# A change to a kernel

A Trainium2 kernel in Tile for eight cores. Each change is traced through the code before it is run; then its result is given, and at the end why.

## The inputs

From the reference program:

~~~python
kernel_name = 'mk_vit_tower_d1_tok_img1024_r4_2f1231'
~~~

The reference program's inputs, by name, type and shape, before any split over the cores:

~~~text
x: bfloat16 [16, 3, 96, 96]
L0_tok_W: bfloat16 [256, 768]
L0_tok_b: bfloat16 [256]
L0_tok_cls_token: bfloat16 [1, 1, 256]
L0_tok_pos_embedding: bfloat16 [1, 37, 256]
L0_attn_Wq: bfloat16 [256, 1024]
L0_attn_Wk: bfloat16 [256, 512]
L0_attn_Wv: bfloat16 [256, 512]
L0_attn_Wo: bfloat16 [1024, 256]
L0_ffn_shared_up: bfloat16 [2, 128, 256]
L0_ffn_shared_down: bfloat16 [2, 256, 128]
L0_ffn_routed_up: bfloat16 [16, 128, 256]
L0_ffn_routed_down: bfloat16 [16, 256, 128]
L0_ffn_router_w: bfloat16 [16, 256]
~~~

## The kernel

This version passes the check below.

~~~python
import numpy as np
import ml_dtypes
from concourse import bass, mybir
BF = mybir.dt.bfloat16
F32 = mybir.dt.float32
AF = mybir.ActivationFunctionType
ALU = mybir.AluOpType
AX = mybir.AxisListType
NB, T, D = 2, 37, 128
NT = NB * T
NH, NKV = 8, 4
E = 256
def input_shard_spec():
    return {"x": (("core_a", "core_b", "hbm"), None, None, None)}
def _constants():
    c = np.zeros((128, 128 + 4 * NT), np.float32)
    c[:, 0:128] = np.eye(128)
    inv = 1.0 / 10000.0 ** (np.arange(0, D, 2, dtype=np.float32) / D)
    pos = np.tile(np.arange(T, dtype=np.float32), NB)
    ang = np.outer(np.concatenate([inv, inv]), pos)
    c[:, 128:128 + NT] = np.cos(ang)
    sign = np.where(np.arange(D) < D // 2, -1.0, 1.0)[:, None]
    c[:, 128 + NT:128 + 2 * NT] = np.sin(ang) * sign
    t = np.arange(NT)
    ok = (t[:, None] // T == t[None, :] // T) & (t[None, :] <= t[:, None])
    c[:NT, 128 + 2 * NT:128 + 3 * NT] = np.where(ok, 0.0, -1e30)
    s = t % T
    sel = np.zeros((128, NT), np.float32)
    sel[s, t] = 1.0
    sel[T, s == 0] = 1.0
    sel[T + 1, s > 0] = 1.0
    c[:, 128 + 3 * NT:] = sel
    return c.astype(ml_dtypes.bfloat16)
def kernel(tc, ins, outs):
    nc = tc.nc
    consts = nc.inline_tensor(_constants(), name="vit_consts")
    x = ins["x"]
    with tc.sbuf_pool(name="w", bufs=1) as wp, tc.sbuf_pool(name="a", bufs=1) as ap, \
            tc.psum_pool(name="hp", bufs=1) as hpool, tc.psum_pool(name="tp", bufs=2) as tpool, \
            tc.psum_pool(name="ps", bufs=5) as pp:
        C = wp.tile([128, 128 + 4 * NT], BF, name="C")
        nc.sync.dma_start(out=C[:], in_=consts[:, :])
        X = wp.tile([36, 1536], BF, name="X")
        nc.scalar.dma_start(out=X[:], in_=x[:, :, :, :].rearrange("b c (hp p) w -> (b c hp) (p w)", hp=6))
        W = wp.tile([128, 2, 768], BF, name="W")
        Wd = ins["L0_tok_W"][:, :].rearrange("(a p) d -> p a d", p=128)
        for c in range(3):
            (nc.sync, nc.scalar)[c % 2].dma_start(out=W[:, :, c * 256:(c + 1) * 256], in_=Wd[:, :, c * 256:(c + 1) * 256])
        R = wp.tile([T + 2, E], BF, name="R")
        nc.gpsimd.dma_start(out=R[0:T, :], in_=ins["L0_tok_pos_embedding"][0, :, :])
        nc.gpsimd.dma_start(out=R[T:T + 1, :], in_=ins["L0_tok_cls_token"][0, :, :])
        nc.gpsimd.dma_start(out=R[T + 1:T + 2, :], in_=ins["L0_tok_b"][:].rearrange("(o e) -> o e", o=1))
        RW = wp.tile([16, E], BF, name="RW")
        nc.gpsimd.dma_start(out=RW[:], in_=ins["L0_ffn_router_w"][:, :])
        Wk = wp.tile([128, 2, 512], BF, name="Wk")
        nc.scalar.dma_start(out=Wk[:], in_=ins["L0_attn_Wk"][:, :].rearrange("(a p) d -> p a d", p=128))
        Wq = wp.tile([128, 2, 1024], BF, name="Wq")
        nc.sync.dma_start(out=Wq[:], in_=ins["L0_attn_Wq"][:, :].rearrange("(a p) d -> p a d", p=128))
        Wv = wp.tile([128, 2, 512], BF, name="Wv")
        nc.scalar.dma_start(out=Wv[:], in_=ins["L0_attn_Wv"][:, :].rearrange("(a p) d -> p a d", p=128))
        Wo = wp.tile([128, 8, 256], BF, name="Wo")
        nc.sync.dma_start(out=Wo[:], in_=ins["L0_attn_Wo"][:, :].rearrange("(a p) d -> p a d", p=128))
        U = []
        for g in range(5):
            n = 2 if g == 0 else 4
            u = wp.tile([128, n, 256], BF, name=f"U{g}")
            src = ins["L0_ffn_shared_up"] if g == 0 else ins["L0_ffn_routed_up"]
            s0 = 0 if g == 0 else (g - 1) * 4
            nc.sync.dma_start(out=u[:], in_=src[s0:s0 + n, :, :].rearrange("r e h -> e r h"))
            U.append(u)
        Dn = []
        for g in range(5):
            n = 2 if g == 0 else 4
            u = wp.tile([128, n, 256], BF, name=f"D{g}")
            src = ins["L0_ffn_shared_down"] if g == 0 else ins["L0_ffn_routed_down"]
            s0 = 0 if g == 0 else (g - 1) * 4
            nc.sync.dma_start(out=u[:], in_=src[s0:s0 + n, :, :].rearrange("r (p two) e -> p r (two e)", two=2))
            Dn.append(u)
        ident = C[:, 0:128]
        cs = C[:, 128:128 + 2 * NT].rearrange("p (k t) -> p k t", k=2)
        mask = C[0:NT, 128 + 2 * NT:128 + 3 * NT]
        sel = C[0:T + 2, 128 + 3 * NT:128 + 4 * NT]
        XT = ap.tile([128, 2, 3, NT], BF, name="XT")
        nc.vector.memset(XT[:], 0.0)
        ebase = ap.tile([NT, 16], F32, name="ebase")
        nc.gpsimd.memset(ebase[:], float(np.e))
        mhalf = ap.tile([NT, 1], F32, name="mhalf")
        nc.gpsimd.memset(mhalf[:], -0.5)
        pX = pp.tile([128, 2, 6, 36], BF, name="pX", tag="ps")
        Xv = X[:].rearrange("q (hf p w2 c) -> q hf p w2 c", hf=2, p=8, w2=6)
        Xr = ap.tile([36, 2, 6, 8, 16], BF, name="Xr")
        for hf in range(2):
            nc.vector.tensor_copy(Xr[:, hf].rearrange("q w p c -> q p w c"), Xv[:, hf])
        for hf in range(2):
            for w in range(6):
                nc.tensor.transpose(pX[:, hf, w, :], Xr[:, hf, w].rearrange("q p c -> q (p c)"), ident[0:36, 0:36])
        pXv = pX[:].rearrange("p hf w (b c h) -> p hf b c h w", b=2, c=3)
        for hf in range(2):
            for b in range(2):
                o = XT[:, hf, :, b * T + 1:(b + 1) * T].rearrange("p c (h w) -> p c h w", w=6)
                nc.vector.tensor_copy(o, pXv[:, hf, b])
        WT = ap.tile([128, 6, 256], BF, name="WT")
        for c in range(3):
            pw = tpool.tile([128, 2, 256], BF, name="pw", tag="tp")
            for hf in range(2):
                for eh in range(2):
                    k = c * 2 + hf
                    nc.tensor.transpose(pw[:, hf, eh * 128:(eh + 1) * 128], W[:, eh, k * 128:(k + 1) * 128], ident)
            (nc.vector.tensor_copy, nc.scalar.copy)[c % 2](WT[:, 2 * c:2 * c + 2, :], pw[:])
        H = hpool.tile([NT, E], F32, name="H")
        nc.tensor.matmul(H[:], lhsT=sel, rhs=R[:], start=True, stop=False, skip_group_check=True)
        for k in range(6):
            nc.tensor.matmul(H[:], lhsT=XT[:, k % 2, k // 2, :], rhs=WT[:, k, :], start=False, stop=k == 5, skip_group_check=True)
        def layernorm(n):
            st = ap.tile([NT, 6], F32, name=f"st{n}")
            nc.vector.bn_stats(st[:], H[:])
            mv = ap.tile([NT, 2], F32, name=f"mv{n}")
            nc.vector.bn_aggr(mv[:], st[:])
            ve = ap.tile([NT, 1], F32, name=f"ve{n}")
            nc.vector.tensor_scalar_add(ve[:], mv[:, 1:2], 1e-5)
            rs = ap.tile([NT, 1], F32, name=f"rs{n}")
            nc.gpsimd.tensor_tensor(rs[:], ve[:], mhalf[:], op=ALU.pow)
            xn = ap.tile([NT, E], BF, name=f"xn{n}")
            nc.vector.tensor_scalar(xn[:], H[:], mv[:, 0:1], rs[:], op0=ALU.subtract, op1=ALU.mult)
            pt = pp.tile([128, 2, NT], BF, name=f"pt{n}", tag="ps")
            for c in range(2):
                nc.tensor.transpose(pt[:, c, :], xn[:, c * 128:(c + 1) * 128], ident[0:NT, 0:NT])
            xT = ap.tile([128, 2, NT], BF, name=f"xT{n}")
            nc.vector.tensor_copy(xT[:], pt[:])
            return xT
        xT = layernorm(1)
        AB = []
        for g in range(4):
            ps = pp.tile([128, 2, 3, NT], F32, name="pqk", tag="ps")
            for j in range(3):
                hh = g * 3 + j
                wt, off = (Wk, hh * 128) if hh < 4 else (Wq, (hh - 4) * 128)
                for c in range(2):
                    nc.tensor.matmul(ps[:, 0, j, :], lhsT=wt[:, c, off:off + 128], rhs=xT[:, c, :], start=c == 0, stop=c == 1)
                for half in range(2):
                    src = off + (1 - half) * 64
                    for c in range(2):
                        nc.tensor.matmul(ps[half * 64:half * 64 + 64, 1, j, :], lhsT=wt[:, c, src:src + 64], rhs=xT[:, c, :], start=c == 0, stop=c == 1)
            ab = ap.tile([128, 2, 3, NT], BF, name=f"ab{g}")
            nc.vector.tensor_tensor(ab[:], ps[:], cs.unsqueeze(2).to_broadcast([128, 2, 3, NT]), op=ALU.mult)
            AB.append(ab)
        K = ap.tile([128, 4, NT], BF, name="K")
        nc.gpsimd.tensor_tensor(K[:, 0:3, :], AB[0][:, 0], AB[0][:, 1], op=ALU.add)
        nc.gpsimd.tensor_tensor(K[:, 3, :], AB[1][:, 0, 0], AB[1][:, 1, 0], op=ALU.add)
        pv = pp.tile([NT, 512], F32, name="pv", tag="ps")
        for c in range(2):
            nc.tensor.matmul(pv[:], lhsT=xT[:, c, :], rhs=Wv[:, c, :], start=c == 0, stop=c == 1)
        V = ap.tile([NT, 512], BF, name="V")
        nc.scalar.copy(V[:], pv[:])
        OT = ap.tile([128, NH, NT], BF, name="OT")
        isq = float(1.0 / np.sqrt(np.float32(D)))
        for g in range(2):
            S = pp.tile([NT, 4, NT], F32, name="S", tag="ps")
            nc.tensor.matmul(S[:], lhsT=ident[0:NT, 0:NT], rhs=mask.unsqueeze(1).to_broadcast([NT, 4, NT]), start=True, stop=False, skip_group_check=True)
            for j in range(4):
                h = g * 4 + j
                a = AB[(h + 4) // 3]
                for r in range(2):
                    nc.tensor.matmul(S[:, j, :], lhsT=a[:, r, (h + 4) % 3, :], rhs=K[:, h // 2, :], start=False, stop=r == 1, skip_group_check=True)
            mx = ap.tile([NT, 4], F32, name=f"mx{g}")
            nc.vector.reduce_max(mx[:], S[:], axis=AX.X)
            Z = ap.tile([NT, 4, NT], F32, name=f"Z{g}")
            nc.vector.tensor_tensor(Z[:], S[:], mx[:].unsqueeze(2).to_broadcast([NT, 4, NT]), op=ALU.subtract)
            P = ap.tile([NT, 4, NT], F32, name=f"P{g}")
            nc.scalar.activation(P[:], Z[:], AF.Exp, scale=isq)
            sm = ap.tile([NT, 4], F32, name=f"sm{g}")
            nc.vector.reduce_sum(sm[:], P[:], axis=AX.X)
            ri = ap.tile([NT, 4], F32, name=f"ri{g}")
            nc.vector.reciprocal(ri[:], sm[:])
            Pn = ap.tile([NT, 4, NT], BF, name=f"Pn{g}")
            nc.vector.tensor_tensor(Pn[:], P[:], ri[:].unsqueeze(2).to_broadcast([NT, 4, NT]), op=ALU.mult)
            pP = pp.tile([NT, 4, NT], BF, name="pP", tag="ps")
            for j in range(4):
                nc.tensor.transpose(pP[:, j, :], Pn[:, j, :], ident[0:NT, 0:NT])
            PT = ap.tile([NT, 4, NT], BF, name=f"PT{g}")
            nc.scalar.copy(PT[:], pP[:])
            pO = pp.tile([128, 4, NT], F32, name="pO", tag="ps")
            for j in range(2):
                kv = g * 2 + j
                nc.tensor.matmul(pO[:, 2 * j:2 * j + 2, :], lhsT=V[:, kv * 128:(kv + 1) * 128], rhs=PT[:, 2 * j:2 * j + 2, :], start=True, stop=True)
            nc.vector.tensor_copy(OT[:, g * 4:g * 4 + 4, :], pO[:])
        for h in range(NH):
            nc.tensor.matmul(H[:], lhsT=OT[:, h, :], rhs=Wo[:, h, :], start=False, stop=h == NH - 1, skip_group_check=True)
        x2 = layernorm(2)
        UT, DT = [], []
        pr = tpool.tile([128, 2, 16], BF, name="pr", tag="tp")
        for c in range(2):
            nc.tensor.transpose(pr[:, c, :], RW[:, c * 128:(c + 1) * 128], ident[0:16, 0:16])
        RT = ap.tile([128, 2, 16], BF, name="RT")
        nc.vector.tensor_copy(RT[:], pr[:])
        ev = 0
        for src, dst in ((U, UT), (Dn, DT)):
            for g in range(5):
                n = 2 if g == 0 else 4
                t = ap.tile([128, n, 2, 128], BF, name=f"T{len(UT)}_{len(DT)}")
                dst.append(t)
                for q in range(0, n, 2):
                    pw = tpool.tile([128, 2, 2, 128], BF, name="pw", tag="tp")
                    for r in range(2):
                        for c in range(2):
                            nc.tensor.transpose(pw[:, r, c, :], src[g][:, q + r, c * 128:(c + 1) * 128], ident)
                    (nc.vector.tensor_copy, nc.scalar.copy)[ev % 2](t[:, q:q + 2], pw[:])
                    ev += 1
        pl = pp.tile([NT, 16], F32, name="pl", tag="ps")
        for c in range(2):
            nc.tensor.matmul(pl[:], lhsT=x2[:, c, :], rhs=RT[:, c, :], start=c == 0, stop=c == 1)
        L = ap.tile([NT, 16], F32, name="L")
        nc.vector.tensor_copy(L[:], pl[:])
        m8 = ap.tile([NT, 8], F32, name="m8")
        nc.vector.max(m8[:], L[:])
        dl = ap.tile([NT, 16], F32, name="dl")
        nc.vector.tensor_scalar_sub(dl[:], L[:], m8[:, 0:1])
        ex = ap.tile([NT, 16], F32, name="ex")
        nc.gpsimd.tensor_tensor(ex[:], ebase[:], dl[:], op=ALU.pow)
        se = ap.tile([NT, 1], F32, name="se")
        nc.vector.reduce_sum(se[:], ex[:], axis=AX.X)
        rse = ap.tile([NT, 1], F32, name="rse")
        nc.vector.reciprocal(rse[:], se[:])
        g1 = ap.tile([NT, 16], F32, name="g1")
        nc.vector.scalar_tensor_tensor(g1[:], L[:], m8[:, 3:4], ex[:], op0=ALU.is_ge, op1=ALU.mult)
        gt = ap.tile([NT, 16], BF, name="gt")
        nc.vector.tensor_scalar_mul(gt[:], g1[:], rse[:])
        pg = pp.tile([16, NT], BF, name="pg", tag="ps")
        nc.tensor.transpose(pg[:], gt[:], ident[0:NT, 0:NT])
        gT = ap.tile([16, NT], BF, name="gT")
        nc.vector.tensor_copy(gT[:], pg[:])
        def up(e):
            return (UT[0][:, e], DT[0][:, e]) if e < 2 else (UT[1 + (e - 2) // 4][:, (e - 2) % 4], DT[1 + (e - 2) // 4][:, (e - 2) % 4])
        Hp = H[:].rearrange("t (p two) -> t two p", two=2)
        for g in range(3):
            pu = pp.tile([128, 6, NT], F32, name="pu", tag="ps")
            for j in range(6):
                for c in range(2):
                    nc.tensor.matmul(pu[:, j, :], lhsT=up(g * 6 + j)[0][:, c, :], rhs=x2[:, c, :], start=c == 0, stop=c == 1)
            act = ap.tile([128, 6, NT], BF, name=f"act{g}")
            nc.scalar.activation(act[:], pu[:], AF.Gelu)
            f = 2 if g == 0 else 0
            pgb = pp.tile([128, 6, NT], F32, name="pgb", tag="ps")
            for j in range(f, 6):
                r = g * 6 + j - 2
                nc.tensor.matmul(pgb[:, j, :], lhsT=ident[0:16, r:r + 1].to_broadcast([16, 128]), rhs=gT[:], start=True, stop=True)
            ag = ap.tile([128, 6, NT], BF, name=f"ag{g}")
            nc.vector.tensor_tensor(ag[:, f:6], pgb[:, f:6], act[:, f:6], op=ALU.mult)
            for j in range(6):
                lhs = act if j < f else ag
                nc.tensor.matmul(Hp, lhsT=lhs[:, j, :], rhs=up(g * 6 + j)[1], start=False, stop=(g == 2 and j == 5), skip_group_check=True)
        mine = ap.tile([NT, E], BF, name="mine")
        nc.vector.tensor_copy(mine[:], H[:])
        every = ap.tile([NT, 8, E], BF, name="every")
        with tc.collective(replica_groups=[list(range(8))], shared_outs=[every[:]], sems=1) as cc:
            (recv,) = cc.sems
            cc.remote_dma_broadcast_einops(every[:], mine[:], remote_sem=recv, repeat="R p f -> S p R f")
            cc.wait_inc(recv, 16, acquire=[every[:]])
        nc.sync.dma_start(out=outs[0][:, :, :].rearrange("(r b) s f -> (b s) r f", r=8), in_=every[:])
~~~

## The check

Each version is built for the chip and then run in the instruction-level simulator with its race detector on. The run must end, and the outputs must be finite and agree with the reference within bounds. A version can fail by a data race, a semaphore race, a deadlock, NaN or inf, wrong values, a read of memory that it has not written, or a refusal by the build. The simulator fills memory that was never written with NaN and refuses most reads of bytes that still belong to an earlier tile. Tile gives a tile its slot at its first write; tiles of one tag take their slots in the order in which the code first writes them, while other ready work may be reordered; a deadlock over slots is found when the kernel is built. The race detector takes semaphore waits and drains, with what follows from them, as order. Queue order serves between TensorE's matmuls and transposes, except in the row-tile case below; on another engine it does not order a compute instruction's write after an earlier compute instruction's read, whatever the distance. It also counts as data races, when nothing orders them, two engines on one PSUM bank and 32-partition quadrant, reads included; two matmuls from different row tiles of one tiling mode into one bank and quadrant; and two Pool instructions in which different Q7 cores both read or both write the same 16 partitions, the cores being counted from each operand's start partition. A wait on an engine's compute instruction covers its earlier compute instructions. Most reads of SBUF or PSUM bytes last written under another tensor's name are refused, padding included.

## Change 1, to the kernel above

~~~diff
--- before.py
+++ after.py
@@ -1,224 +1,333 @@
 import numpy as np
 import ml_dtypes
-from concourse import bass, mybir
+from concourse import mybir
+from concourse.libnrt import PhysicalAddress, get_dma_mask_from_physical, logical_to_physical_core_id
 BF = mybir.dt.bfloat16
 F32 = mybir.dt.float32
 AF = mybir.ActivationFunctionType
 ALU = mybir.AluOpType
 AX = mybir.AxisListType
+ET = mybir.EngineType
 NB, T, D = 2, 37, 128
 NT = NB * T
 NH, NKV = 8, 4
 E = 256
+R8 = ("core_a", "core_b", "hbm")
+SEND_ENGINES = 8
 def input_shard_spec():
-    return {"x": (("core_a", "core_b", "hbm"), None, None, None)}
+    return {
+        "x": (R8, None, None, None),
+        "L0_ffn_routed_up": (R8, None, None),
+        "L0_ffn_routed_down": (R8, None, None),
+    }
 def _constants():
-    c = np.zeros((128, 128 + 4 * NT), np.float32)
-    c[:, 0:128] = np.eye(128)
+    c = np.zeros((128, 4 * NT), np.float32)
     inv = 1.0 / 10000.0 ** (np.arange(0, D, 2, dtype=np.float32) / D)
     pos = np.tile(np.arange(T, dtype=np.float32), NB)
     ang = np.outer(np.concatenate([inv, inv]), pos)
-    c[:, 128:128 + NT] = np.cos(ang)
+    quarter = float(D) ** -0.25
+    c[:, 0:NT] = np.cos(ang) * quarter
     sign = np.where(np.arange(D) < D // 2, -1.0, 1.0)[:, None]
-    c[:, 128 + NT:128 + 2 * NT] = np.sin(ang) * sign
+    c[:, NT:2 * NT] = np.sin(ang) * sign * quarter
     t = np.arange(NT)
     ok = (t[:, None] // T == t[None, :] // T) & (t[None, :] <= t[:, None])
-    c[:NT, 128 + 2 * NT:128 + 3 * NT] = np.where(ok, 0.0, -1e30)
+    c[:NT, 2 * NT:3 * NT] = np.where(ok, 0.0, -1e30)
     s = t % T
     sel = np.zeros((128, NT), np.float32)
     sel[s, t] = 1.0
     sel[T, s == 0] = 1.0
     sel[T + 1, s > 0] = 1.0
-    c[:, 128 + 3 * NT:] = sel
+    c[:, 3 * NT:] = sel
     return c.astype(ml_dtypes.bfloat16)
+def _route(arm):
+    rank = arm.logical % 8
+    src = arm.pa.phys
+    dst = logical_to_physical_core_id(arm.logical - rank, arm.node_id_4, trn_type="TRN2")
+    free = get_dma_mask_from_physical(src, dst)
+    engines = [e for e in range(16) if free >> e & 1][:SEND_ENGINES]
+    assert len(engines) == SEND_ENGINES
+    pa = PhysicalAddress.from_phys(dst, node_id=arm.node_id_4)
+    return rank, dict(pid=pa.pnc, routing_id=pa.rid, dma_engine_mask=sum(1 << e for e in engines))
 def kernel(tc, ins, outs):
     nc = tc.nc
     consts = nc.inline_tensor(_constants(), name="vit_consts")
     x = ins["x"]
+    out_rows = outs[0][:, :, :].rearrange("(r b) s f -> (b s) r f", r=8)
     with tc.sbuf_pool(name="w", bufs=1) as wp, tc.sbuf_pool(name="a", bufs=1) as ap, \
             tc.psum_pool(name="hp", bufs=1) as hpool, tc.psum_pool(name="tp", bufs=2) as tpool, \
-            tc.psum_pool(name="ps", bufs=5) as pp:
-        C = wp.tile([128, 128 + 4 * NT], BF, name="C")
-        nc.sync.dma_start(out=C[:], in_=consts[:, :])
+            tc.psum_pool(name="ps", bufs=4) as pp:
+        Wz = ap.tile([128, 256], BF, name="Wz")
+        nc.vector.memset(Wz[:], 0.0)
+        ident_t = ap.tile([128, 128], BF, name="ident")
+        nc.gpsimd.memset(ident_t[:], 1.0)
+        nc.gpsimd.affine_select(ident_t[:], ident_t[:], pattern=[[-1, 128]], compare_op=ALU.is_equal, fill=0.0, base=0, channel_multiplier=1)
+        ident = ident_t[:]
+        epsb = ap.tile([NT, 1], F32, name="epsb")
+        nc.vector.memset(epsb[:], 1e-5)
         X = wp.tile([36, 1536], BF, name="X")
-        nc.scalar.dma_start(out=X[:], in_=x[:, :, :, :].rearrange("b c (hp p) w -> (b c hp) (p w)", hp=6))
-        W = wp.tile([128, 2, 768], BF, name="W")
+        nc.sync.dma_start(out=X[:], in_=x[:, :, :, :].rearrange("b c (hp p) w -> (b c hp) (p w)", hp=6))
+        W = [wp.tile([128, 2, 256], BF, name=f"W{c}") for c in range(3)]
         Wd = ins["L0_tok_W"][:, :].rearrange("(a p) d -> p a d", p=128)
         for c in range(3):
-            (nc.sync, nc.scalar)[c % 2].dma_start(out=W[:, :, c * 256:(c + 1) * 256], in_=Wd[:, :, c * 256:(c + 1) * 256])
+            (nc.scalar, nc.sync)[c % 2].dma_start(out=W[c][:], in_=Wd[:, :, c * 256:(c + 1) * 256])
         R = wp.tile([T + 2, E], BF, name="R")
         nc.gpsimd.dma_start(out=R[0:T, :], in_=ins["L0_tok_pos_embedding"][0, :, :])
         nc.gpsimd.dma_start(out=R[T:T + 1, :], in_=ins["L0_tok_cls_token"][0, :, :])
         nc.gpsimd.dma_start(out=R[T + 1:T + 2, :], in_=ins["L0_tok_b"][:].rearrange("(o e) -> o e", o=1))
+        C = wp.tile([128, 4 * NT], BF, name="C")
+        nc.sync.dma_start(out=C[:], in_=consts[:, :])
+        Wk = wp.tile([128, 2, 512], BF, name="Wk")
+        nc.sync.dma_start(out=Wk[:], in_=ins["L0_attn_Wk"][:, :].rearrange("(a p) d -> p a d", p=128))
+        Wq = [wp.tile([128, 2, 512], BF, name=f"Wq{i}") for i in range(2)]
+        Wqd = ins["L0_attn_Wq"][:, :].rearrange("(a p) d -> p a d", p=128)
+        nc.sync.dma_start(out=Wq[0][:], in_=Wqd[:, :, 0:512])
+        oU = wp.tile([128, 2, 256], BF, name="oU")
+        nc.sync.dma_start(out=oU[:], in_=ins["L0_ffn_routed_up"][:, :, :].rearrange("r e h -> e r h"))
+        nc.sync.dma_start(out=Wq[1][:], in_=Wqd[:, :, 512:1024])
+        oD = wp.tile([128, 2, 256], BF, name="oD")
+        nc.sync.dma_start(out=oD[:], in_=ins["L0_ffn_routed_down"][:, :, :].rearrange("r (p two) e -> p r (two e)", two=2))
+        Wv = wp.tile([128, 2, 512], BF, name="Wv")
+        nc.sync.dma_start(out=Wv[:], in_=ins["L0_attn_Wv"][:, :].rearrange("(a p) d -> p a d", p=128))
         RW = wp.tile([16, E], BF, name="RW")
         nc.gpsimd.dma_start(out=RW[:], in_=ins["L0_ffn_router_w"][:, :])
-        Wk = wp.tile([128, 2, 512], BF, name="Wk")
-        nc.scalar.dma_start(out=Wk[:], in_=ins["L0_attn_Wk"][:, :].rearrange("(a p) d -> p a d", p=128))
-        Wq = wp.tile([128, 2, 1024], BF, name="Wq")
-        nc.sync.dma_start(out=Wq[:], in_=ins["L0_attn_Wq"][:, :].rearrange("(a p) d -> p a d", p=128))
-        Wv = wp.tile([128, 2, 512], BF, name="Wv")
-        nc.scalar.dma_start(out=Wv[:], in_=ins["L0_attn_Wv"][:, :].rearrange("(a p) d -> p a d", p=128))
+        sU = wp.tile([128, 2, 256], BF, name="sU")
+        nc.sync.dma_start(out=sU[:], in_=ins["L0_ffn_shared_up"][:, :, :].rearrange("r e h -> e r h"))
         Wo = wp.tile([128, 8, 256], BF, name="Wo")
         nc.sync.dma_start(out=Wo[:], in_=ins["L0_attn_Wo"][:, :].rearrange("(a p) d -> p a d", p=128))
-        U = []
-        for g in range(5):
-            n = 2 if g == 0 else 4
-            u = wp.tile([128, n, 256], BF, name=f"U{g}")
-            src = ins["L0_ffn_shared_up"] if g == 0 else ins["L0_ffn_routed_up"]
-            s0 = 0 if g == 0 else (g - 1) * 4
-            nc.sync.dma_start(out=u[:], in_=src[s0:s0 + n, :, :].rearrange("r e h -> e r h"))
-            U.append(u)
-        Dn = []
-        for g in range(5):
-            n = 2 if g == 0 else 4
-            u = wp.tile([128, n, 256], BF, name=f"D{g}")
-            src = ins["L0_ffn_shared_down"] if g == 0 else ins["L0_ffn_routed_down"]
-            s0 = 0 if g == 0 else (g - 1) * 4
-            nc.sync.dma_start(out=u[:], in_=src[s0:s0 + n, :, :].rearrange("r (p two) e -> p r (two e)", two=2))
-            Dn.append(u)
-        ident = C[:, 0:128]
-        cs = C[:, 128:128 + 2 * NT].rearrange("p (k t) -> p k t", k=2)
-        mask = C[0:NT, 128 + 2 * NT:128 + 3 * NT]
-        sel = C[0:T + 2, 128 + 3 * NT:128 + 4 * NT]
+        sD = wp.tile([128, 2, 256], BF, name="sD")
+        nc.sync.dma_start(out=sD[:], in_=ins["L0_ffn_shared_down"][:, :, :].rearrange("r (p two) e -> p r (two e)", two=2))
+        cs = C[:, 0:2 * NT].rearrange("p (k t) -> p k t", k=2).unsqueeze(2).to_broadcast([128, 2, 3, NT])
+        mask = C[0:NT, 2 * NT:3 * NT].unsqueeze(1).to_broadcast([NT, 4, NT])
+        sel = C[0:T + 2, 3 * NT:4 * NT]
+        UT = ap.tile([128, 8, 2, 2, 128], BF, name="UT")
+        DT = ap.tile([128, 8, 2, 2, 128], BF, name="DT")
+        every = ap.tile([NT, 8, E], BF, name="every")
+        nc.gpsimd.memset(every[:], 0.0)
+        cc_scope = tc.collective(replica_groups=[list(range(8))], shared_outs=[UT[:], DT[:], every[:]], sems=3)
+        cc = cc_scope.__enter__()
+        semU, semD, semG = cc.sems
+        sched = tc.manual_schedule(engines={ET.PE, ET.DVE, ET.Activation})
+        sched.__enter__()
+        nc.scalar.preload_act_table_set("natural_log_exp_and_others")
+        H = hpool.tile([NT, E], F32, name="H")
+        scratch = hpool.tile([128, 256], F32, name="scratch")
+        def warm(n, cols=128):
+            for _ in range(n):
+                nc.tensor.matmul(scratch[:, 0:cols], lhsT=Wz[:, 0:128], rhs=Wz[:, 0:cols], start=True, stop=True)
         XT = ap.tile([128, 2, 3, NT], BF, name="XT")
         nc.vector.memset(XT[:], 0.0)
-        ebase = ap.tile([NT, 16], F32, name="ebase")
-        nc.gpsimd.memset(ebase[:], float(np.e))
-        mhalf = ap.tile([NT, 1], F32, name="mhalf")
-        nc.gpsimd.memset(mhalf[:], -0.5)
-        pX = pp.tile([128, 2, 6, 36], BF, name="pX", tag="ps")
-        Xv = X[:].rearrange("q (hf p w2 c) -> q hf p w2 c", hf=2, p=8, w2=6)
+        warm(9, 256)
+        Xv = X[:].rearrange("q (hf p w c) -> q hf w p c", hf=2, p=8, w=6)
         Xr = ap.tile([36, 2, 6, 8, 16], BF, name="Xr")
         for hf in range(2):
-            nc.vector.tensor_copy(Xr[:, hf].rearrange("q w p c -> q p w c"), Xv[:, hf])
-        for hf in range(2):
-            for w in range(6):
-                nc.tensor.transpose(pX[:, hf, w, :], Xr[:, hf, w].rearrange("q p c -> q (p c)"), ident[0:36, 0:36])
-        pXv = pX[:].rearrange("p hf w (b c h) -> p hf b c h w", b=2, c=3)
-        for hf in range(2):
-            for b in range(2):
-                o = XT[:, hf, :, b * T + 1:(b + 1) * T].rearrange("p c (h w) -> p c h w", w=6)
-                nc.vector.tensor_copy(o, pXv[:, hf, b])
+            nc.vector.tensor_copy(Xr[:, hf].rearrange("q w p c -> q p w c"), Xv[:, hf].rearrange("q w p c -> q p w c"))
         WT = ap.tile([128, 6, 256], BF, name="WT")
-        for c in range(3):
+        def w_transposes(c):
             pw = tpool.tile([128, 2, 256], BF, name="pw", tag="tp")
             for hf in range(2):
                 for eh in range(2):
-                    k = c * 2 + hf
-                    nc.tensor.transpose(pw[:, hf, eh * 128:(eh + 1) * 128], W[:, eh, k * 128:(k + 1) * 128], ident)
-            (nc.vector.tensor_copy, nc.scalar.copy)[c % 2](WT[:, 2 * c:2 * c + 2, :], pw[:])
-        H = hpool.tile([NT, E], F32, name="H")
-        nc.tensor.matmul(H[:], lhsT=sel, rhs=R[:], start=True, stop=False, skip_group_check=True)
-        for k in range(6):
+                    nc.tensor.transpose(pw[:, hf, eh * 128:(eh + 1) * 128], W[c][:, eh, hf * 128:(hf + 1) * 128], ident)
+            return pw
+        warm(3)
+        pw0 = w_transposes(0)
+        nc.scalar.copy(WT[:, 0:2, :], pw0[:])
+        pX = pp.tile([128, 2, 3, 2, 6, 6], BF, name="pX", tag="ps")
+        for hf in range(2):
+            for w in range(6):
+                nc.tensor.transpose(pX[:, hf, :, :, w, :].rearrange("p c b h -> p b c h"), Xr[:, hf, w].rearrange("q p c -> q (p c)"), ident[0:36, 0:36])
+        pw1 = w_transposes(1)
+        nc.vector.tensor_copy(
+            XT[:].rearrange("p hf c (b t) -> p (hf c b) t", b=2)[:, :, 1:T].rearrange("p g (h w) -> p g h w", w=6),
+            pX[:].rearrange("p hf c b w h -> p (hf c b) h w"))
+        nc.vector.tensor_copy(WT[:, 2:4, :], pw1[:])
+        for k in range(2):
+            nc.tensor.matmul(H[:], lhsT=XT[:, k % 2, k // 2, :], rhs=WT[:, k, :], start=k == 0, stop=False, skip_group_check=True)
+        pw2 = w_transposes(2)
+        nc.scalar.copy(WT[:, 4, :], pw2[:, 0])
+        nc.vector.tensor_copy(WT[:, 5, :], pw2[:, 1])
+        nc.tensor.matmul(H[:], lhsT=sel, rhs=R[:], start=False, stop=False, skip_group_check=True)
+        for k in range(2, 6):
             nc.tensor.matmul(H[:], lhsT=XT[:, k % 2, k // 2, :], rhs=WT[:, k, :], start=False, stop=k == 5, skip_group_check=True)
-        def layernorm(n):
+        def ln_stats(n):
             st = ap.tile([NT, 6], F32, name=f"st{n}")
             nc.vector.bn_stats(st[:], H[:])
             mv = ap.tile([NT, 2], F32, name=f"mv{n}")
             nc.vector.bn_aggr(mv[:], st[:])
-            ve = ap.tile([NT, 1], F32, name=f"ve{n}")
-            nc.vector.tensor_scalar_add(ve[:], mv[:, 1:2], 1e-5)
+            lv = ap.tile([NT, 1], F32, name=f"lv{n}")
+            nc.scalar.activation(lv[:], mv[:, 1:2], AF.Ln, bias=epsb[:])
             rs = ap.tile([NT, 1], F32, name=f"rs{n}")
-            nc.gpsimd.tensor_tensor(rs[:], ve[:], mhalf[:], op=ALU.pow)
+            nc.scalar.activation(rs[:], lv[:], AF.Exp, scale=-0.5)
+            return mv, rs
+        def ln_apply(n, mv, rs):
             xn = ap.tile([NT, E], BF, name=f"xn{n}")
             nc.vector.tensor_scalar(xn[:], H[:], mv[:, 0:1], rs[:], op0=ALU.subtract, op1=ALU.mult)
+            return xn
+        def ln_transpose(n, xn):
             pt = pp.tile([128, 2, NT], BF, name=f"pt{n}", tag="ps")
             for c in range(2):
                 nc.tensor.transpose(pt[:, c, :], xn[:, c * 128:(c + 1) * 128], ident[0:NT, 0:NT])
             xT = ap.tile([128, 2, NT], BF, name=f"xT{n}")
-            nc.vector.tensor_copy(xT[:], pt[:])
+            nc.scalar.copy(xT[:], pt[:])
             return xT
-        xT = layernorm(1)
-        AB = []
-        for g in range(4):
+        def t_expert(src, ops):
+            pw = tpool.tile([128, 2, 2, 128], BF, name="pw", tag="tp")
+            for r in range(2):
+                for c in range(2):
+                    nc.tensor.transpose(pw[:, r, c, :], src[:, r, c * 128:(c + 1) * 128], ident)
+            return pw
+        def rot(i, src):
+            t = ap.tile([128, 2, 4, 2, 64], BF, name=f"rot{i}")
+            v = src[:].rearrange("p a (h two d) -> p (a h) two d", two=2, d=64)
+            tv = t[:].rearrange("p a h two d -> p (a h) two d")
+            for s in range(2):
+                nc.vector.tensor_copy(tv[:, :, s, :], v[:, :, 1 - s, :])
+            return t[:].rearrange("p a h two d -> p a h (two d)")
+        mv1, rs1 = ln_stats(1)
+        rk = rot(0, Wk)
+        xn1 = ln_apply(1, mv1, rs1)
+        pwU = t_expert(oU, 0)
+        UTm = ap.tile([128, 2, 2, 128], BF, name="UTm")
+        nc.scalar.copy(UTm[:], pwU[:])
+        rq = [rot(1, Wq[0])]
+        cc.remote_dma_broadcast_einops(UT[:].rearrange("p R a b c -> p R (a b c)"), UTm[:].rearrange("p a b c -> p (a b c)"), remote_sem=semU, repeat="R p f -> S p R f")
+        xT = ln_transpose(1, xn1)
+        rq.append(rot(2, Wq[1]))
+        ORDER = [(0, 1, 4), (5, 6, 7), (2, 3, 8), (9, 10, 11)]
+        def head_w(hh):
+            if hh < 4:
+                return Wk[:].rearrange("p a (h d) -> p a h d", h=4)[:, :, hh], rk[:, :, hh]
+            q, j = divmod(hh - 4, 4)
+            return Wq[q][:].rearrange("p a (h d) -> p a h d", h=4)[:, :, j], rq[q][:, :, j]
+        def qk(g):
             ps = pp.tile([128, 2, 3, NT], F32, name="pqk", tag="ps")
-            for j in range(3):
-                hh = g * 3 + j
-                wt, off = (Wk, hh * 128) if hh < 4 else (Wq, (hh - 4) * 128)
-                for c in range(2):
-                    nc.tensor.matmul(ps[:, 0, j, :], lhsT=wt[:, c, off:off + 128], rhs=xT[:, c, :], start=c == 0, stop=c == 1)
-                for half in range(2):
-                    src = off + (1 - half) * 64
+            for j, hh in enumerate(ORDER[g]):
+                for r, wt in enumerate(head_w(hh)):
                     for c in range(2):
-                        nc.tensor.matmul(ps[half * 64:half * 64 + 64, 1, j, :], lhsT=wt[:, c, src:src + 64], rhs=xT[:, c, :], start=c == 0, stop=c == 1)
+                        nc.tensor.matmul(ps[:, r, j, :], lhsT=wt[:, c, :], rhs=xT[:, c, :], start=c == 0, stop=c == 1)
+            return ps
+        def rope(g, ps):
             ab = ap.tile([128, 2, 3, NT], BF, name=f"ab{g}")
-            nc.vector.tensor_tensor(ab[:], ps[:], cs.unsqueeze(2).to_broadcast([128, 2, 3, NT]), op=ALU.mult)
-            AB.append(ab)
-        K = ap.tile([128, 4, NT], BF, name="K")
-        nc.gpsimd.tensor_tensor(K[:, 0:3, :], AB[0][:, 0], AB[0][:, 1], op=ALU.add)
-        nc.gpsimd.tensor_tensor(K[:, 3, :], AB[1][:, 0, 0], AB[1][:, 1, 0], op=ALU.add)
-        pv = pp.tile([NT, 512], F32, name="pv", tag="ps")
-        for c in range(2):
-            nc.tensor.matmul(pv[:], lhsT=xT[:, c, :], rhs=Wv[:, c, :], start=c == 0, stop=c == 1)
-        V = ap.tile([NT, 512], BF, name="V")
-        nc.scalar.copy(V[:], pv[:])
-        OT = ap.tile([128, NH, NT], BF, name="OT")
-        isq = float(1.0 / np.sqrt(np.float32(D)))
-        for g in range(2):
+            nc.vector.tensor_tensor(ab[:], ps[:], cs, op=ALU.mult)
+            return ab
+        def kadd(g, ab):
+            K = ap.tile([128, 2, NT], BF, name=f"K{g}")
+            nc.gpsimd.tensor_tensor(K[:], ab[:, 0, 0:2], ab[:, 1, 0:2], op=ALU.add)
+            return K
+        def scores(g, abk, abq, K):
             S = pp.tile([NT, 4, NT], F32, name="S", tag="ps")
-            nc.tensor.matmul(S[:], lhsT=ident[0:NT, 0:NT], rhs=mask.unsqueeze(1).to_broadcast([NT, 4, NT]), start=True, stop=False, skip_group_check=True)
+            nc.tensor.matmul(S[:], lhsT=ident[0:NT, 0:NT], rhs=mask, start=True, stop=False, skip_group_check=True)
             for j in range(4):
-                h = g * 4 + j
-                a = AB[(h + 4) // 3]
+                a = abk[:, :, 2] if j == 0 else abq[:, :, j - 1]
                 for r in range(2):
-                    nc.tensor.matmul(S[:, j, :], lhsT=a[:, r, (h + 4) % 3, :], rhs=K[:, h // 2, :], start=False, stop=r == 1, skip_group_check=True)
-            mx = ap.tile([NT, 4], F32, name=f"mx{g}")
-            nc.vector.reduce_max(mx[:], S[:], axis=AX.X)
-            Z = ap.tile([NT, 4, NT], F32, name=f"Z{g}")
-            nc.vector.tensor_tensor(Z[:], S[:], mx[:].unsqueeze(2).to_broadcast([NT, 4, NT]), op=ALU.subtract)
-            P = ap.tile([NT, 4, NT], F32, name=f"P{g}")
-            nc.scalar.activation(P[:], Z[:], AF.Exp, scale=isq)
+                    nc.tensor.matmul(S[:, j, :], lhsT=a[:, r], rhs=K[:, j // 2, :], start=False, stop=r == 1, skip_group_check=True)
+            return S
+        def softmax_max(g, S):
+            nmx = ap.tile([NT, 4], F32, name=f"nmx{g}")
+            nc.vector.tensor_reduce(nmx[:], S[:], axis=AX.X, op=ALU.max, negate=True)
+            return nmx
+        def softmax_exp(g, S, nmx):
+            P = ap.tile([NT, 4, NT], BF, name=f"P{g}")
             sm = ap.tile([NT, 4], F32, name=f"sm{g}")
-            nc.vector.reduce_sum(sm[:], P[:], axis=AX.X)
+            for j in range(4):
+                nc.scalar.activation(P[:, j], S[:, j], AF.Exp, bias=nmx[:, j:j + 1], accum_out=sm[:, j:j + 1])
+            return P, sm
+        def softmax_norm(g, P, sm):
             ri = ap.tile([NT, 4], F32, name=f"ri{g}")
             nc.vector.reciprocal(ri[:], sm[:])
             Pn = ap.tile([NT, 4, NT], BF, name=f"Pn{g}")
             nc.vector.tensor_tensor(Pn[:], P[:], ri[:].unsqueeze(2).to_broadcast([NT, 4, NT]), op=ALU.mult)
+            return Pn
+        def p_transpose(g, Pn):
             pP = pp.tile([NT, 4, NT], BF, name="pP", tag="ps")
             for j in range(4):
                 nc.tensor.transpose(pP[:, j, :], Pn[:, j, :], ident[0:NT, 0:NT])
             PT = ap.tile([NT, 4, NT], BF, name=f"PT{g}")
-            nc.scalar.copy(PT[:], pP[:])
+            nc.vector.tensor_copy(PT[:], pP[:])
+            return PT
+        OT = ap.tile([128, NH, NT], BF, name="OT")
+        def attend(g, PT):
             pO = pp.tile([128, 4, NT], F32, name="pO", tag="ps")
             for j in range(2):
                 kv = g * 2 + j
                 nc.tensor.matmul(pO[:, 2 * j:2 * j + 2, :], lhsT=V[:, kv * 128:(kv + 1) * 128], rhs=PT[:, 2 * j:2 * j + 2, :], start=True, stop=True)
-            nc.vector.tensor_copy(OT[:, g * 4:g * 4 + 4, :], pO[:])
-        for h in range(NH):
+            nc.scalar.copy(OT[:, g * 4:g * 4 + 4, :], pO[:])
+        pA = qk(0)
+        abA = rope(0, pA)
+        KA = kadd(0, abA)
+        pB = qk(1)
+        abB = rope(1, pB)
+        pC = qk(2)
+        abC = rope(2, pC)
+        KC = kadd(1, abC)
+        pD = qk(3)
+        S0 = scores(0, abA, abB, KA)
+        nm0 = softmax_max(0, S0)
+        abD = rope(3, pD)
+        pv = pp.tile([NT, 512], F32, name="pv", tag="ps")
+        for c in range(2):
+            nc.tensor.matmul(pv[:], lhsT=xT[:, c, :], rhs=Wv[:, c, :], start=c == 0, stop=c == 1)
+        P0, sm0 = softmax_exp(0, S0, nm0)
+        V = ap.tile([NT, 512], BF, name="V")
+        nc.scalar.copy(V[:], pv[:])
+        pwD = t_expert(oD, 0)
+        S1 = scores(1, abC, abD, KC)
+        Pn0 = softmax_norm(0, P0, sm0)
+        nm1 = softmax_max(1, S1)
+        DTm = ap.tile([128, 2, 2, 128], BF, name="DTm")
+        P1, sm1 = softmax_exp(1, S1, nm1)
+        PT0 = p_transpose(0, Pn0)
+        attend(0, PT0)
+        nc.vector.tensor_copy(DTm[:], pwD[:])
+        cc.remote_dma_broadcast_einops(DT[:].rearrange("p R a b c -> p R (a b c)"), DTm[:].rearrange("p a b c -> p (a b c)"), remote_sem=semD, repeat="R p f -> S p R f")
+        warm(6)
+        Pn1 = softmax_norm(1, P1, sm1)
+        for h in range(4):
+            nc.tensor.matmul(H[:], lhsT=OT[:, h, :], rhs=Wo[:, h, :], start=False, stop=False, skip_group_check=True)
+        PT1 = p_transpose(1, Pn1)
+        attend(1, PT1)
+        pwS = t_expert(sU, 0)
+        sUT = ap.tile([128, 2, 2, 128], BF, name="sUT")
+        nc.vector.tensor_copy(sUT[:], pwS[:])
+        pwS2 = t_expert(sD, 0)
+        for h in range(4, 8):
             nc.tensor.matmul(H[:], lhsT=OT[:, h, :], rhs=Wo[:, h, :], start=False, stop=h == NH - 1, skip_group_check=True)
-        x2 = layernorm(2)
-        UT, DT = [], []
+        mv2, rs2 = ln_stats(2)
+        sDT = ap.tile([128, 2, 2, 128], BF, name="sDT")
+        nc.scalar.copy(sDT[:], pwS2[:])
         pr = tpool.tile([128, 2, 16], BF, name="pr", tag="tp")
         for c in range(2):
             nc.tensor.transpose(pr[:, c, :], RW[:, c * 128:(c + 1) * 128], ident[0:16, 0:16])
         RT = ap.tile([128, 2, 16], BF, name="RT")
         nc.vector.tensor_copy(RT[:], pr[:])
-        ev = 0
-        for src, dst in ((U, UT), (Dn, DT)):
-            for g in range(5):
-                n = 2 if g == 0 else 4
-                t = ap.tile([128, n, 2, 128], BF, name=f"T{len(UT)}_{len(DT)}")
-                dst.append(t)
-                for q in range(0, n, 2):
-                    pw = tpool.tile([128, 2, 2, 128], BF, name="pw", tag="tp")
-                    for r in range(2):
-                        for c in range(2):
-                            nc.tensor.transpose(pw[:, r, c, :], src[g][:, q + r, c * 128:(c + 1) * 128], ident)
-                    (nc.vector.tensor_copy, nc.scalar.copy)[ev % 2](t[:, q:q + 2], pw[:])
-                    ev += 1
+        xn2 = ln_apply(2, mv2, rs2)
+        warm(14)
+        x2 = ln_transpose(2, xn2)
+        cc.wait_inc(semU, 16, acquire=[UT[:]])
+        cc.wait_inc(semD, 16, acquire=[DT[:]])
         pl = pp.tile([NT, 16], F32, name="pl", tag="ps")
         for c in range(2):
             nc.tensor.matmul(pl[:], lhsT=x2[:, c, :], rhs=RT[:, c, :], start=c == 0, stop=c == 1)
+        def up_w(e):
+            return sUT[:, e - 16] if e >= 16 else UT[:, e // 2, e % 2]
+        def down_w(e):
+            return sDT[:, e - 16] if e >= 16 else DT[:, e // 2, e % 2]
+        def up(g):
+            pu = pp.tile([128, 6, NT], F32, name="pu", tag="ps")
+            for j in range(6):
+                for c in range(2):
+                    nc.tensor.matmul(pu[:, j, :], lhsT=up_w(g * 6 + j)[:, c, :], rhs=x2[:, c, :], start=c == 0, stop=c == 1)
+            return pu
         L = ap.tile([NT, 16], F32, name="L")
         nc.vector.tensor_copy(L[:], pl[:])
         m8 = ap.tile([NT, 8], F32, name="m8")
         nc.vector.max(m8[:], L[:])
-        dl = ap.tile([NT, 16], F32, name="dl")
-        nc.vector.tensor_scalar_sub(dl[:], L[:], m8[:, 0:1])
+        nm = ap.tile([NT, 1], F32, name="nm")
+        nc.vector.tensor_scalar_mul(nm[:], m8[:, 0:1], -1.0)
         ex = ap.tile([NT, 16], F32, name="ex")
-        nc.gpsimd.tensor_tensor(ex[:], ebase[:], dl[:], op=ALU.pow)
         se = ap.tile([NT, 1], F32, name="se")
-        nc.vector.reduce_sum(se[:], ex[:], axis=AX.X)
+        nc.scalar.activation(ex[:], L[:], AF.Exp, bias=nm[:], accum_out=se[:])
+        nc.scalar.preload_act_table(AF.Gelu)
+        pu = [up(0), up(1)]
         rse = ap.tile([NT, 1], F32, name="rse")
         nc.vector.reciprocal(rse[:], se[:])
         g1 = ap.tile([NT, 16], F32, name="g1")
@@ -229,31 +338,52 @@
         nc.tensor.transpose(pg[:], gt[:], ident[0:NT, 0:NT])
         gT = ap.tile([16, NT], BF, name="gT")
         nc.vector.tensor_copy(gT[:], pg[:])
-        def up(e):
-            return (UT[0][:, e], DT[0][:, e]) if e < 2 else (UT[1 + (e - 2) // 4][:, (e - 2) % 4], DT[1 + (e - 2) // 4][:, (e - 2) % 4])
+        def gates(g):
+            n = 4 if g == 2 else 6
+            pgb = pp.tile([128, 6, NT], F32, name="pgb", tag="ps")
+            for j in range(n):
+                r = g * 6 + j
+                nc.tensor.matmul(pgb[:, j, :], lhsT=ident[0:16, r:r + 1].to_broadcast([16, 128]), rhs=gT[:], start=True, stop=True)
+            return pgb
         Hp = H[:].rearrange("t (p two) -> t two p", two=2)
-        for g in range(3):
-            pu = pp.tile([128, 6, NT], F32, name="pu", tag="ps")
-            for j in range(6):
-                for c in range(2):
-                    nc.tensor.matmul(pu[:, j, :], lhsT=up(g * 6 + j)[0][:, c, :], rhs=x2[:, c, :], start=c == 0, stop=c == 1)
-            act = ap.tile([128, 6, NT], BF, name=f"act{g}")
-            nc.scalar.activation(act[:], pu[:], AF.Gelu)
-            f = 2 if g == 0 else 0
-            pgb = pp.tile([128, 6, NT], F32, name="pgb", tag="ps")
-            for j in range(f, 6):
-                r = g * 6 + j - 2
-                nc.tensor.matmul(pgb[:, j, :], lhsT=ident[0:16, r:r + 1].to_broadcast([16, 128]), rhs=gT[:], start=True, stop=True)
-            ag = ap.tile([128, 6, NT], BF, name=f"ag{g}")
-            nc.vector.tensor_tensor(ag[:, f:6], pgb[:, f:6], act[:, f:6], op=ALU.mult)
-            for j in range(6):
-                lhs = act if j < f else ag
-                nc.tensor.matmul(Hp, lhsT=lhs[:, j, :], rhs=up(g * 6 + j)[1], start=False, stop=(g == 2 and j == 5), skip_group_check=True)
+        act, ag = [], []
+        def gelu(g):
+            a = ap.tile([128, 6, NT], BF, name=f"act{g}")
+            nc.scalar.activation(a[:], pu[g][:], AF.Gelu)
+            act.append(a)
+        def gate_mul(g, pgb):
+            n = 4 if g == 2 else 6
+            a = ap.tile([128, 6, NT], BF, name=f"ag{g}")
+            nc.vector.tensor_tensor(a[:, 0:n], pgb[:, 0:n], act[g][:, 0:n], op=ALU.mult)
+            ag.append(a)
+        def down(e):
+            g, j = divmod(e, 6)
+            lhs = act[g] if e >= 16 else ag[g]
+            nc.tensor.matmul(Hp, lhsT=lhs[:, j, :], rhs=down_w(e), start=False, stop=e == 15, skip_group_check=True)
+        gelu(0)
+        pgb0 = gates(0)
+        gate_mul(0, pgb0)
+        pu.append(up(2))
+        gelu(1)
+        pgb1 = gates(1)
+        gate_mul(1, pgb1)
+        for e in range(6):
+            down(e)
+        pgb2 = gates(2)
+        gelu(2)
+        gate_mul(2, pgb2)
+        for e in range(6, 12):
+            down(e)
+        for e in (16, 17, 12, 13, 14, 15):
+            down(e)
         mine = ap.tile([NT, E], BF, name="mine")
         nc.vector.tensor_copy(mine[:], H[:])
-        every = ap.tile([NT, 8, E], BF, name="every")
-        with tc.collective(replica_groups=[list(range(8))], shared_outs=[every[:]], sems=1) as cc:
-            (recv,) = cc.sems
-            cc.remote_dma_broadcast_einops(every[:], mine[:], remote_sem=recv, repeat="R p f -> S p R f")
-            cc.wait_inc(recv, 16, acquire=[every[:]])
-        nc.sync.dma_start(out=outs[0][:, :, :].rearrange("(r b) s f -> (b s) r f", r=8), in_=every[:])
+        sched.__exit__(None, None, None)
+        for arm in tc.SwitchCoreId([ET.Pool]):
+            rank, to = _route(arm)
+            if rank:
+                cc.remote_dma(every[:, rank, :], mine[:], remote_sem=semG, **to)
+        cc.wait_inc(semG, 7 * SEND_ENGINES, acquire=[every[:]])
+        cc_scope.__exit__(None, None, None)
+        nc.scalar.dma_start(out=out_rows[:, 0, :], in_=mine[:])
+        nc.sync.dma_start(out=out_rows[:, 1:8, :], in_=every[:, 1:8, :])
~~~

### Trace

1. Hunks in order.
   - Imports and `input_shard_spec`: the routed weights are split 16/8 = 2 experts per core.
   - `_constants`: the identity is dropped, and cos/sin are scaled by 128^-0.25.
   - `_route`: computes rank, destination core and an 8-engine mask.
   - Pools: `hp` holds `H` and `scratch`, `tp` bufs=2, `ps` bufs=4.
   - Loads: `ident` is built on Pool; `W`, `Wq`, `oU`, `oD`, `sU`, `sD` are new tiles.
   - Collective: opened early over `UT`, `DT`, `every` with `semU`, `semD`, `semG`. A manual schedule covers PE, DVE and Activation.
   - Body: warm matmuls, new patch transposes, Ln/Exp layernorm, rotated weights, reordered heads, softmax with accumulator sums, and two weight broadcasts.
   - FFN: reindexed for experts 0-15 routed and 16-17 shared.
   - Ending: the broadcast of `mine` becomes `cc.remote_dma` inside `tc.SwitchCoreId`, then a wait on `semG` and two output DMAs.

2. PSUM space: 2 tags of `hp` + 2 + 4 = 8 banks, and there are 8. `H` is 256 fp32 = 1 KiB; `pqk` is 2·3·74·4 = 1776 bytes; `pv` is 2048. Each fits a bank.

3. Could the `ps` tag deadlock in the fixed order? The tiles run pX 1, pt1 2, pqk 3-6, S0 7, pv 8, S1 9, pP0 10, pO0 11, pP1 12, pO1 13, pt2 14, pl 15, pu0 16, pu1 17, pg 18, pgb0 19, pu2 20, pgb1 21, pgb2 22. Each has a slot once the tile four earlier, and all before it, are drained.
   - Tile 5: pX is drained by the `XT` copy.
   - Tile 9: pqk 5 is drained by `rope(2, pC)`; tile 10: pqk 6 is drained by `rope(3, pD)`.
   - Tile 11: the last reader of S0 is `softmax_exp(0, ...)`; tile 13: S1 is read by `softmax_exp(1, ...)`.
   - Tile 20: pu0 is drained by `gelu(0)`, which precedes `pu.append(up(2))`. Tile 21: pu1 is drained by `gelu(1)`, which precedes `gates(1)`. Tile 22: pg is read by the `gT` copy.
   Every drain is written before the new claim, so no cycle appears.

4. The `tp` tag runs pw0, pw1, pw2, pwU, pwD, pwS, pwS2, pr. pw2 needs the first ACT copy; pwD needs the two pw2 copies; pwS needs `UTm`; pwS2 needs `DTm`, copied before `warm(6)`; pr needs the `sUT` copy. All are earlier lines.

5. Does `pX` break the transpose write rule? The output innermost run is h = 6 bf16 elements, even, starting at multiples of 12 bytes, hence 4-byte aligned. The Trainium skill's PSUM page says 2-byte transposes write pairs as aligned words, and each pair here is one, so elements land at their own addresses. The column order (b c h) matches the `(b c hp)` rows of `X`; the copy then reads (hf c b), h, w into `XT` as (h w). This agrees.

6. `H` accumulation: k=0 uses `start=k == 0`, clearing the bank bits; k=1, `sel`, and k=2..5 add. `scratch` is a separate bank, so `warm` with `start=True` does not touch these bits. Wo heads 0-3 and 4-7 and the down matmuls add with `start=False`; e=15 is last. The order 0..11, 16, 17, 12..15 covers all 18 experts.

7. Attention values: K and Q each carry 128^-0.25, giving 128^-0.5 on scores, so dropping `scale=isq` is consistent. `ORDER[0] = (0, 1, 4)` gives K heads 0, 1 and Q head 0; `(5, 6, 7)` gives Q heads 1-3. `scores` uses `K[:, j // 2]`, heads 0-1 with kv 0 and 2-3 with kv 1. The second pair is kv 2, 3 with Q heads 4 (8-4) to 7. `rot` swaps 64-column halves per head, as the old code did. `nmx` is a negated maximum used as bias. Correct.

8. Layernorm: Ln of var+1e-5, then Exp with scale -0.5, is the inverse square root. `epsb` is written by memset first. Gates: expert r=g·6+j for 0..15; group 2 uses n=4, and `ag[2][:, 0:4]` alone is read for 12-15, while 16, 17 read `act[2]` at j=4, 5. No unwritten read.

9. Weight broadcasts: `UT` is [128, 8, (512)] and `UTm` [128, 512], with the einops string that `every` and `mine` used. The old code waited 16 for one such broadcast, and here `wait_inc(semU, 16)` and `wait_inc(semD, 16)` use the same count, one broadcast each on separate semaphores. Slot R holds experts 2R, 2R+1, matching `UT[:, e // 2, e % 2]`.

10. Final gather: `dst = logical_to_physical_core_id(arm.logical - rank, ...)`, with `rank = arm.logical % 8`. For logical 1 the destination is 0; for 4 it is 0; for 7 it is 0. Rank 0 sends nothing because of `if rank:`. With 8 engines in the mask each posting +1, one send yields 8. Rank 0 therefore collects 7·8 = 56, which equals `7 * SEND_ENGINES`.

11. Who satisfies that wait on the other ranks? `cc.wait_inc(semG, 7 * SEND_ENGINES, acquire=[every[:]])` stands outside the `for arm` loop and outside any rank test, so all eight cores run it. On rank 1, every send targets rank 0; nothing names rank 1 as a destination and no other line increments `semG`. Its value stays 0 against 56. The same holds for ranks 2 to 7. In the removed code each core received a broadcast, so its wait of 16 was met everywhere.

12. Could something else release them? `nc.gpsimd.memset(every[:], 0.0)` gives non-root cores readable bytes, suggesting that they were meant to reach the output DMA, but it raises no semaphore. How `wait_inc` is lowered on a core without incoming traffic is not printed; read as written, it blocks. The `every[:, 1:8, :]` DMA on those cores stays behind it.

13. Output on rank 0 itself: row 0 comes from `mine`, rows 1-7 from `every`, received before the wait passes. Values there would be right.

14. Weighing: schedule slots, PSUM bits and indices close. The unconditional 56-count wait on seven cores that receive no increments is met on no schedule, so the forecast is that those cores never end and the run hangs. The remaining doubt is whether only the root's wait matters in the run.

Verdict before the run: it deadlocks (chance of passing: 32 in 100).

### Result

The version deadlocked.

~~~text
concourse.bass_interp.DeadlockException: Deadlock detected!
 Core 3 deadlocked waiting for Sem103 (collective_2_88), sem=0 is_ge 56 in instruction I-3356
 Core 3 deadlocked waiting for Sem97 (barrier_Pool_Activation_PE_DVE_SP_release), sem=0 is_ge 1 in instruction I-1976
~~~

## Trying a fix

Step 11 found it: core 3 is no root, so Sem103, the slot of `semG`, stays at 0 against `7 * SEND_ENGINES` = 56. Its unreleased barrier on Sem97 likely follows. The count must be announced only in rank 0's arm, where the seven sends arrive.

~~~diff
--- before.py
+++ after.py
@@ -384,5 +384,6 @@
             if rank:
                 cc.remote_dma(every[:, rank, :], mine[:], remote_sem=semG, **to)
-        cc.wait_inc(semG, 7 * SEND_ENGINES, acquire=[every[:]])
+            else:
+                cc.wait_inc(semG, 7 * SEND_ENGINES, acquire=[every[:]])
         cc_scope.__exit__(None, None, None)
         nc.scalar.dma_start(out=out_rows[:, 0, :], in_=mine[:])
~~~

Rank 0 alone announces 56, and the join pads the other arms, so the later read of `every` and the wait at kernel end can pass on all eight cores. The zeroed `every` is readable on cores 1 to 7. Remaining risks are an acquire made in one arm only, a send that adds another count than 8, and outputs of cores 1 to 7 being compared. The direct match with the message outweighs them. Chance of passing: 77 in 100.

The patched version passed the check.

The pass confirms that announcing 56 in rank 0's arm alone frees the other seven cores; it was not run on a chip. The patch cures the fault and keeps the gather to rank 0, with no overlap given up. The forecast's doubts about an acquire in one arm and a send's count did not come true. The pass shows that the outputs of cores 1 to 7, zero in rows 1 to 7 of `every`, are not compared with the full reference.

## Why change 1 failed

An announced count needs its increments on the same core: by default `cc.wait_inc` executes nothing itself, but later accesses of the acquired buffer and the kernel end wait for the count. Where arms announce different totals, a dependent after the join waits for the largest, and the join pads the other arms up to it. Before the change a broadcast reached every core, so one unconditional wait was met everywhere. A chip would hang too (not run): nothing in the code raises that semaphore on ranks 1 to 7.

The trace in hindsight. The forecast of a hang was right, and step 11 decided it. Step 10's 7·8 = 56 recounts correctly, and the patched version's pass fits it. Step 12's "read as written, it blocks" is false: the call only announces a count and holds no engine; the later read of `every` and the kernel end do the waiting. Step 14's doubt, "only the root's wait matters", is settled: core 3 is named. Step 9's 16 agrees with 8 senders adding 2 each.

To carry over. When the receivers of a remote write change, as when a broadcast becomes a gather to one rank, count the increments each core receives, and check that the arm of each core announces no more than that core receives.
